# First raw-Bass version of an RK4 neuron scan fused with a routed and shared FFN, pipelined across five engines by hand-placed semaphores

A Trainium2 kernel in raw Bass, reviewed for correctness before it was run.

## The reference

~~~python
import numpy as np
import jax
import jax.numpy as jnp
def _softmax(x, axis=-1):
    return jax.nn.softmax(x, axis=axis)
def _gelu(x):
    return jax.nn.gelu(x, approximate=True)
def _silu(x):
    return jax.nn.silu(x)
def _sigmoid(x):
    return jax.nn.sigmoid(x)
def _layernorm(x, axis=-1, eps=1e-05):
    m = jnp.mean(x, axis=axis, keepdims=True)
    v = jnp.var(x, axis=axis, keepdims=True)
    return (x - m) / jnp.sqrt(v + eps)
def _scatter_add(tgt, idx, src, axis=0):
    return tgt.at[idx].add(src)
def _segment_sum(src, seg, n):
    return jax.ops.segment_sum(src, seg, n)
kernel_name = 'mk_adaln_ffn_d1_seqx_r8_b13512'
def setup_inputs(seed: int=0):
    np.random.seed(seed)
    _w = jnp.asarray
    def _rec_inputs():
        import jax
        import jax.numpy as jnp
        _rk = jax.random.key(seed)
        x = 8.748e-05 + 1 * jax.random.normal(jax.random.fold_in(_rk, 1), (32, 32, 256), jnp.float32)
        _lenS = 32 - jax.random.randint(jax.random.fold_in(_rk, 7), (32,), 0, max(1, 32 // 4) + 1, jnp.int32)
        _lenS2 = 32 - jax.random.randint(jax.random.fold_in(_rk, 8), (32,), 0, max(1, 32 // 4) + 1, jnp.int32)
        cond_2048 = -9.80646e-05 + 1.00041 * jax.random.normal(jax.random.fold_in(_rk, 11), (32, 256), jnp.float32)
        return (x, cond_2048)
    x, cond_2048 = _rec_inputs()
    def _L0_cond_setup():
        import jax, jax.numpy as jnp
        import numpy as np
        DT = 0.01
        EPSILON = 0.08
        ALPHA = 0.7
        BETA = 0.8
        CLAMP = 20.0
        B, T, N = (32, 128, 256)
        def _derivative(q, p, drive, coupling, bias):
            i_couple = jnp.tanh(q) @ coupling.T
            dq = q - q ** 3 / 3.0 - p + drive + i_couple + bias
            dp = EPSILON * (q + ALPHA - BETA * p)
            return (dq, dp)
        def _rk4_step(q, p, drive, coupling, bias):
            dq1, dp1 = _derivative(q, p, drive, coupling, bias)
            dq2, dp2 = _derivative(q + 0.5 * DT * dq1, p + 0.5 * DT * dp1, drive, coupling, bias)
            dq3, dp3 = _derivative(q + 0.5 * DT * dq2, p + 0.5 * DT * dp2, drive, coupling, bias)
            dq4, dp4 = _derivative(q + DT * dq3, p + DT * dp3, drive, coupling, bias)
            q_next = q + DT / 6.0 * (dq1 + 2 * dq2 + 2 * dq3 + dq4)
            p_next = p + DT / 6.0 * (dp1 + 2 * dp2 + 2 * dp3 + dp4)
            q_next = jnp.clip(q_next, -CLAMP, CLAMP)
            p_next = jnp.clip(p_next, -CLAMP, CLAMP)
            return (q_next, p_next)
        key = jax.random.key(seed)
        k1, k2, k3, k4 = jax.random.split(key, 4)
        return {'q0': jax.random.normal(k1, (B, N), dtype=jnp.float32), 'p0': jax.random.normal(k2, (B, N), dtype=jnp.float32), 'input_drive_seq': jax.random.normal(k3, (B, T, N), dtype=jnp.float32), 'coupling': jax.random.normal(k4, (N, N), dtype=jnp.float32) * 0.01, 'bias': jnp.zeros((N,), dtype=jnp.float32)}
    _L0_cond_all = _L0_cond_setup()
    _L0_cond_in = {k: v for k, v in _L0_cond_all.items() if k in ('coupling', 'bias')}
    del _L0_cond_all
    def _L0_ffn_setup():
        import jax, jax.numpy as jnp
        import numpy as np
        B, S, H = (1, 128, 256)
        E = 32
        K = 4
        I = 96
        SI = 512
        WSCALE = 0.02
        key = jax.random.key(seed)
        ks = jax.random.split(key, 8)
        inp = {'hidden_states': jax.random.normal(ks[0], (B, S, H), jnp.float32), 'router_w': jax.random.normal(ks[1], (H, E), jnp.float32) * WSCALE, 'w_gate': jax.random.normal(ks[2], (E, H, I), jnp.float32) * WSCALE, 'w_up': jax.random.normal(ks[3], (E, H, I), jnp.float32) * WSCALE, 'w_down': jax.random.normal(ks[4], (E, I, H), jnp.float32) * WSCALE, 'ws_gate': jax.random.normal(ks[5], (H, SI), jnp.float32) * WSCALE, 'ws_up': jax.random.normal(ks[6], (H, SI), jnp.float32) * WSCALE, 'ws_down': jax.random.normal(ks[7], (SI, H), jnp.float32) * WSCALE}
        return inp
    _L0_ffn_all = _L0_ffn_setup()
    _L0_ffn_in = {k: v for k, v in _L0_ffn_all.items() if k in ('router_w', 'w_gate', 'w_up', 'w_down', 'ws_gate', 'ws_up', 'ws_down')}
    del _L0_ffn_all
    return {'x': x, 'cond_2048': cond_2048, 'L0_cond_coupling': _L0_cond_in['coupling'], 'L0_cond_bias': _L0_cond_in['bias'], 'L0_ffn_router_w': _L0_ffn_in['router_w'], 'L0_ffn_w_gate': _L0_ffn_in['w_gate'], 'L0_ffn_w_up': _L0_ffn_in['w_up'], 'L0_ffn_w_down': _L0_ffn_in['w_down'], 'L0_ffn_ws_gate': _L0_ffn_in['ws_gate'], 'L0_ffn_ws_up': _L0_ffn_in['ws_up'], 'L0_ffn_ws_down': _L0_ffn_in['ws_down']}
def reference(x, cond_2048, L0_cond_coupling, L0_cond_bias, L0_ffn_router_w, L0_ffn_w_gate, L0_ffn_w_up, L0_ffn_w_down, L0_ffn_ws_gate, L0_ffn_ws_up, L0_ffn_ws_down):
    import jax
    import jax.numpy as jnp
    def _L0_cond_ref(q0, p0, input_drive_seq, coupling, bias):
        import jax, jax.numpy as jnp
        import numpy as np
        DT = 0.01
        EPSILON = 0.08
        ALPHA = 0.7
        BETA = 0.8
        CLAMP = 20.0
        B, T, N = (32, 128, 256)
        def _derivative(q, p, drive, coupling, bias):
            i_couple = jnp.tanh(q) @ coupling.T
            dq = q - q ** 3 / 3.0 - p + drive + i_couple + bias
            dp = EPSILON * (q + ALPHA - BETA * p)
            return (dq, dp)
        def _rk4_step(q, p, drive, coupling, bias):
            dq1, dp1 = _derivative(q, p, drive, coupling, bias)
            dq2, dp2 = _derivative(q + 0.5 * DT * dq1, p + 0.5 * DT * dp1, drive, coupling, bias)
            dq3, dp3 = _derivative(q + 0.5 * DT * dq2, p + 0.5 * DT * dp2, drive, coupling, bias)
            dq4, dp4 = _derivative(q + DT * dq3, p + DT * dp3, drive, coupling, bias)
            q_next = q + DT / 6.0 * (dq1 + 2 * dq2 + 2 * dq3 + dq4)
            p_next = p + DT / 6.0 * (dp1 + 2 * dp2 + 2 * dp3 + dp4)
            q_next = jnp.clip(q_next, -CLAMP, CLAMP)
            p_next = jnp.clip(p_next, -CLAMP, CLAMP)
            return (q_next, p_next)
        drive_tbn = jnp.swapaxes(input_drive_seq, 0, 1)
        def scan_fn(carry, drive):
            q, p = carry
            q, p = _rk4_step(q, p, drive, coupling, bias)
            return ((q, p), q)
        (_, _), q_trace_tbn = jax.lax.scan(scan_fn, (q0, p0), drive_tbn)
        return jnp.swapaxes(q_trace_tbn, 0, 1)
    def _L0_ffn_ref(hidden_states, router_w, w_gate, w_up, w_down, ws_gate, ws_up, ws_down):
        import jax, jax.numpy as jnp
        import numpy as np
        B, S, H = (1, 128, 256)
        E = 32
        K = 4
        I = 96
        SI = 512
        WSCALE = 0.02
        b, s, h = hidden_states.shape
        x = hidden_states.reshape(-1, h)
        T = x.shape[0]
        shared = jax.nn.silu(x @ ws_gate) * (x @ ws_up) @ ws_down
        logits = x @ router_w
        probs = jax.nn.softmax(logits.astype(jnp.float32), axis=-1)
        topw, topi = jax.lax.top_k(probs, K)
        topw = topw / jnp.sum(topw, axis=-1, keepdims=True)
        topw = topw.astype(hidden_states.dtype)
        combine = jnp.zeros((T, E), hidden_states.dtype).at[jnp.arange(T)[:, None], topi].add(topw)
        g = jnp.einsum('th,ehi->eti', x, w_gate)
        u = jnp.einsum('th,ehi->eti', x, w_up)
        hmid = jax.nn.silu(g) * u
        routed = jnp.einsum('eti,te,eih->th', hmid, combine, w_down)
        return (shared + routed).reshape(b, s, h)
    x = x + _L0_ffn_ref(_L0_cond_ref(cond_2048, cond_2048, x, L0_cond_coupling, L0_cond_bias), L0_ffn_router_w, L0_ffn_w_gate, L0_ffn_w_up, L0_ffn_w_down, L0_ffn_ws_gate, L0_ffn_ws_up, L0_ffn_ws_down)
    return x
_drawn_inputs = setup_inputs
def setup_inputs(seed=0):
    import zlib
    import numpy as np
    out = dict(_drawn_inputs(seed))
    spreads = {'L0_cond_bias': (0.0, 0.8)}
    factors = {'cond_2048': 2.973,
     'L0_cond_coupling': 8.0,
     'L0_ffn_router_w': 8.0,
     'L0_ffn_w_gate': 8.0,
     'L0_ffn_w_up': 8.0,
     'L0_ffn_w_down': 8.0,
     'L0_ffn_ws_gate': 3.049,
     'L0_ffn_ws_up': 2.955,
     'L0_ffn_ws_down': 3.012}
    for name, (base, spread) in spreads.items():
        noise = np.random.default_rng([zlib.crc32(name.encode()), seed]).standard_normal(out[name].shape)
        drawn = base * np.exp(spread * noise) if base else spread * noise
        out[name] = jnp.asarray(drawn.astype(out[name].dtype))
    for name, factor in factors.items():
        out[name] = (out[name] * factor).astype(out[name].dtype)
    return out
~~~

## The kernel

A first version; none has passed the check yet.

The kernel integrates the 32-step FitzHugh–Nagumo scan with the features on partitions, and runs the mixture-of-experts FFN one chunk of four time steps behind it. Matmul operands of the FFN are split into fp16 high and low parts to keep near-fp32 accuracy, and routing uses top-8, match-replace and a tanh-based exponential. Recovery `p` is stored shifted by ALPHA/BETA, and drive, bias and shift are folded into one pre-scaled term. Each compute engine runs its own `Fori` over chunks 2 to 7, and counters scaled by the chunk number order the hand-offs in it.

~~~python
import concourse.bass as bass
from concourse import mybir
from contextlib import ExitStack
F32 = mybir.dt.float32
F16 = mybir.dt.float16
ALU = mybir.AluOpType
ACT = mybir.ActivationFunctionType
P = 128
B, T, H = 32, 32, 256
E, I, SI, TOPK = 32, 96, 512, 4
NH = H // P
SPC = P // B
NC = T // SPC
SW = NH * B
GT = 4
GC = GT * P
NG = (E * I + SI) // GC
NGR = E * I // GC
UW = 8 * I
NU = E // 8 + 1
NCONV = 3 * NH * NU
HID = NG * GC
STG = 4 * SPC
DT, EPS, ALPHA, BETA, CLAMP = 0.01, 0.08, 0.7, 0.8, 20.0
CQ = [DT / 2, DT / 2, DT, DT / 6]
CP = [v * EPS for v in CQ]
CPSUM = [DT / 6 * EPS * w for w in (1, 2, 2, 1)]
PSHIFT = ALPHA / BETA
WSCALE = 16.0
CSCALE = 1024.0
HSCALE = 1.0 / (WSCALE * CSCALE * 16.0)
LOW = -1.0e30
HIGH = 1.0e30
def build(nc, x, cond, coupling, bias, router_w, w_gate, w_up, w_down, ws_gate, ws_up, ws_down, out):
    ctx = ExitStack()
    with ctx:
        def sb(name, shape, dt=F32):
            return ctx.enter_context(nc.sbuf_tensor(name, shape, dt))
        def pb(name, shape, dt=F32):
            return ctx.enter_context(nc.psum_tensor(name, shape, dt))
        def sem(name):
            return ctx.enter_context(nc.semaphore(name))
        x_tok = sb("x_tok", [P, NC, H])
        drive = sb("drive", [P, NC, NH, SPC, B])
        bias_col = sb("bias_col", [P, NH])
        bias_dt = sb("bias_dt", [P, NH])
        cond_row = sb("cond_row", [B, H])
        coup_row = sb("coup_row", [P, NH, H])
        coupT = sb("coupT", [P, NH, H])
        router = sb("router", [P, NH, E])
        identf = sb("identf", [P, P])
        ident16 = sb("ident16", [P, P], F16)
        selector = sb("selector", [P, HID], F16)
        q_new = sb("q_new", [P, NH, SPC, B])
        q_raw = sb("q_raw", [P, NH, B])
        q_hi = sb("q_hi", [P, NH, SPC, B], F16)
        q_lo = sb("q_lo", [P, NH, SPC, B], F16)
        tok_hi = sb("tok_hi", [P, NH, SPC * B], F16)
        tok_lo = sb("tok_lo", [P, NH, SPC * B], F16)
        y = sb("y", [P, 3, NH, B])
        th = sb("th", [P, NH, B])
        sq = sb("sq", [P, NH, B])
        cubic = sb("cubic", [P, NH, B])
        base = sb("base", [P, NH, B])
        base3 = sb("base3", [P, NH, B])
        qdp = sb("qdp", [P, NH, B])
        qd_half = sb("qd_half", [P, NH, B])
        qd_full = sb("qd_full", [P, NH, B])
        dq = sb("dq", [P, 3, NH, B])
        dsum = sb("dsum", [P, 4, NH, B])
        slope = sb("slope", [P, NH, B])
        pk = sb("pk", [P, 4, NH, B])
        pacc = sb("pacc", [P, 4, NH, B])
        stage_g = sb("stage_g", [P, 2, NH, UW])
        stage_u = sb("stage_u", [P, 2, NH, UW])
        stage_d = sb("stage_d", [P, 2, UW // P, H])
        wg_hi = sb("wg_hi", [P, NH, HID], F16)
        wg_lo = sb("wg_lo", [P, NH, HID], F16)
        wu_hi = sb("wu_hi", [P, NH, HID], F16)
        wu_lo = sb("wu_lo", [P, NH, HID], F16)
        wd_hi = sb("wd_hi", [P, HID // P, H], F16)
        wd_lo = sb("wd_lo", [P, HID // P, H], F16)
        silu = sb("silu", [P, 2, GC])
        gu = sb("gu", [P, 2, GC])
        hid = sb("hid", [P, 2, GC])
        hid_hi = sb("hid_hi", [P, NG, GC], F16)
        hid_lo = sb("hid_lo", [P, NG, GC], F16)
        logit = sb("logit", [P, E + TOPK])
        top8 = sb("top8", [P, 8])
        half_max = sb("half_max", [P, 1])
        tz = sb("tz", [P, E])
        ez_den = sb("ez_den", [P, E])
        ez_rec = sb("ez_rec", [P, E])
        ez = sb("ez", [P, E])
        marked = sb("marked", [P, E + TOPK])
        ez_top = sb("ez_top", [P, E])
        ez_sum = sb("ez_sum", [P, 1])
        ez_inv = sb("ez_inv", [P, 1])
        comb = sb("comb", [P, E])
        comb16 = sb("comb16", [P, P], F16)
        combT = sb("combT", [P, P], F16)
        part = sb("part", [P, H])
        res = sb("res", [P, NC, H])
        ps_gate = [pb(f"ps_gate{i}", [P, GC]) for i in range(2)]
        ps_up = [pb(f"ps_up{i}", [P, GC]) for i in range(2)]
        ps_comb = pb("ps_comb", [P, GC])
        ps_out = pb("ps_out", [P, 2 * H])
        ps_scan = pb("ps_scan", [P, GC])
        ps_misc = pb("ps_misc", [P, GC])
        ps_logit = ps_misc[:, 0:E]
        ps_combT = ps_misc[:, P:P + P // 2].bitcast(F16)
        ps_coupled = ps_scan[:, 0:SW].rearrange("p (n b) -> p n b", n=NH)
        cond_in, bias_in, coup_in, router_in = sem("cond_in"), sem("bias_in"), sem("coup_in"), sem("router_in")
        x0_in, x_in = sem("x0_in"), sem("x_in")
        w_in = [[sem(f"w{kind}_in{u}") for kind in "gud"] for u in range(NU)]
        zeroed, ident_ok, consts_ok, sel_ok = sem("zeroed"), sem("ident_ok"), sem("consts_ok"), sem("sel_ok")
        coup_mm, coup_ok, cond_mm = sem("coup_mm"), sem("coup_ok"), sem("cond_mm")
        bias_ok, xT_mm, drive_ok = sem("bias_ok"), sem("xT_mm"), sem("drive_ok")
        w_hi_ok, w_lo_ok = sem("w_hi_ok"), sem("w_lo_ok")
        y_ok, p_ok, th_ok, coupled = sem("y_ok"), sem("p_ok"), sem("th_ok"), sem("coupled")
        sq_ok, qd_ok, dq_ok, dsum_ok = sem("sq_ok"), sem("qd_ok"), sem("dq_ok"), sem("dsum_ok")
        slope_ok, cubic_ok, qdp_ok, base_ok, base3_ok, pacc_ok, raw_ok = (
            sem("slope_ok"), sem("cubic_ok"), sem("qdp_ok"), sem("base_ok"), sem("base3_ok"), sem("pacc_ok"),
            sem("raw_ok"))
        qhi_ok, qlo_ok, tok_ok = sem("qhi_ok"), sem("qlo_ok"), sem("tok_ok")
        gate_mm, up_mm, comb_mm, down_mm = sem("gate_mm"), sem("up_mm"), sem("comb_mm"), sem("down_mm")
        silu_ok, gu_ok, hid_ok, hhi_ok, hlo_ok = (
            sem("silu_ok"), sem("gu_ok"), sem("hid_ok"), sem("hhi_ok"), sem("hlo_ok"))
        logit_mm, logit_ok, half_ok, tz_ok = sem("logit_mm"), sem("logit_ok"), sem("half_ok"), sem("tz_ok")
        route_step, comb_hi_ok, comb_lo_ok = sem("route_step"), sem("comb_hi_ok"), sem("comb_lo_ok")
        combT_mm, combT_ok = sem("combT_mm"), sem("combT_ok")
        part_ok, res_ok, out_sent = sem("part_ok"), sem("res_ok"), sem("out_sent")
        def first(c):
            return isinstance(c, int) and c == 0
        def arg(s, k):
            return q_new[:, :, (s - 1) % SPC, :] if k == 0 else y[:, k - 1, :, :]
        def pieces_for(g):
            return 3 * NH * min(NU, ((g + 1) * GC - 1) // UW + 1)
        def weight_piece(u, kind, n):
            width = UW if u < NU - 1 else SI
            if kind < 2:
                cols = slice(u * UW, u * UW + width)
                hi, lo = ((wg_hi, wg_lo), (wu_hi, wu_lo))[kind]
                return (stage_g, stage_u)[kind][:, u % 2, n, 0:width], hi[:, n, cols], lo[:, n, cols]
            half = width // P // NH
            tiles = slice(u * UW // P + n * half, u * UW // P + (n + 1) * half)
            return stage_d[:, u % 2, n * half:(n + 1) * half, :], wd_hi[:, tiles, :], wd_lo[:, tiles, :]
        PIECES_0 = [[i - 1] if i >= 1 else [] for i in range(STG + 1)]
        PIECES_1 = [[STG + i] if STG + i < NCONV else [] for i in range(STG + 1)]
        NO_PIECES = [[]] * (STG + 1)
        def ps_xT(c, n):
            bank = (ps_gate[1], ps_up[0], ps_up[1], ps_comb)[c % 4]
            return bank[:, n * P:(n + 1) * P]
        def units_of(g):
            def tiles(kind, group):
                return [(kind, group, t) for t in range(GT)]
            down = tiles("down", (g - 2) % NG)
            if g == 0:
                return tiles("gate", g) + tiles("up", g) + down
            if g == 1:
                return tiles("gate", g) + [("comb", 0, 0)] + tiles("up", g) + [("comb", g, 0)] + down
            return tiles("gate", g) + tiles("up", g) + [("comb", g, 0)] + down
        UNITS = [u for g in range(NG) for u in units_of(g)]
        def slot_of(kind, g):
            last = max(i for i, u in enumerate(UNITS) if u[:2] == (kind, g))
            return last * STG // len(UNITS) + 1
        block = ctx.enter_context(nc.Block())
        @block.sync
        def _(sp):
            steps = x.rearrange("b (c s) h -> s b c h", s=SPC)
            sp.dma_start(cond_row[:, :], cond).then_inc(cond_in, 16)
            sp.dma_start(coup_row[:, :, :], coupling.rearrange("(n p) k -> p n k", p=P)).then_inc(coup_in, 16)
            sp.dma_start(bias_col[:, :], bias.rearrange("(n p) -> p n", p=P),
                         allow_slow_non_contiguous=True).then_inc(bias_in, 16)
            for s in range(SPC):
                sp.dma_start(x_tok[s * B:(s + 1) * B, 0, :], steps[s, :, 0, :]).then_inc(x0_in, 16)
            for u in range(NU):
                if u >= 2:
                    sp.wait_ge(w_hi_ok, 3 * NH * (u - 1))
                    sp.wait_ge(w_lo_ok, 3 * NH * (u - 1))
                routed = u < NU - 1
                for kind, (dst, w, ws) in enumerate(((stage_g, w_gate, ws_gate), (stage_u, w_up, ws_up))):
                    for n in range(NH):
                        if routed:
                            sp.dma_start(dst[:, u % 2, n, :].rearrange("p (e i) -> p e i", i=I),
                                         w[8 * u:8 * u + 8, n * P:(n + 1) * P, :].rearrange("e p i -> p e i"))\
                                .then_inc(w_in[u][kind], 16)
                        else:
                            sp.dma_start(dst[:, u % 2, n, 0:SI], ws[n * P:(n + 1) * P, :]).then_inc(w_in[u][kind], 16)
                wd = w_down.rearrange("e i h -> (e i) h")[u * UW:(u + 1) * UW, :] if routed else ws_down
                tiles = wd.shape[0] // P
                sp.dma_start(stage_d[:, u % 2, 0:tiles, :], wd.rearrange("(t p) h -> p t h", p=P))\
                    .then_inc(w_in[u][2], 16)
                if u == 0:
                    for s in range(SPC):
                        sp.dma_start(x_tok[s * B:(s + 1) * B, 1:NC, :], steps[s, :, 1:NC, :]).then_inc(x_in, 16)
                    sp.dma_start(router[:, :, :], router_w.rearrange("(n p) e -> p n e", p=P)).then_inc(router_in, 16)
            outs = out.rearrange("b (c s) h -> c s b h", s=SPC)
            for c in range(NC):
                sp.wait_ge(res_ok, c + 1)
                for s in range(SPC):
                    sp.dma_start(outs[c, s], res[s * B:(s + 1) * B, c, :]).then_inc(out_sent, 16)
            sp.wait_ge(out_sent, 16 * NC * SPC)
        @block.gpsimd
        def _(pool):
            nc.gpsimd.memset(identf[:, :], 0.0).then_inc(zeroed, 1)
            nc.gpsimd.memset(ident16[:, :], 0.0).then_inc(zeroed, 1)
            pool.wait_ge(zeroed, 2)
            for m in (identf, ident16):
                nc.gpsimd.affine_select(out=m[:, :], in_=m[:, :], compare_op=ALU.not_equal, fill=1.0, base=0,
                                        pattern=[[-1, P]], channel_multiplier=1).then_inc(ident_ok, 1)
            def sums(c, s, k):
                n, done = c * STG + 4 * s + k, c * SPC + s
                q, d = arg(s, 0), drive[:, c, :, s, :]
                pool.wait_ge(y_ok, n + 1)
                nc.gpsimd.tensor_tensor(sq[:, :, :], arg(s, k), arg(s, k), ALU.mult).then_inc(sq_ok, 1)
                if k == 0:
                    nc.gpsimd.tensor_tensor(qd_half[:, :, :], q, d, ALU.add).then_inc(qd_ok, 1)
                    pool.wait_ge(qd_ok, 2 * done + 1)
                    nc.gpsimd.tensor_tensor(qd_full[:, :, :], qd_half[:, :, :], d, ALU.add).then_inc(qd_ok, 1)
                    return
                nc.gpsimd.tensor_tensor(dq[:, k - 1, :, :], arg(s, k), q, ALU.subtract).then_inc(dq_ok, 1)
                pool.wait_ge(dq_ok, 3 * done + k)
                if k == 1:
                    nc.gpsimd.tensor_tensor(dsum[:, 0, :, :], dq[:, 0, :, :], d, ALU.add).then_inc(dsum_ok, 1)
                elif k == 2:
                    for i in range(2):
                        pool.wait_ge(dsum_ok, 4 * done + i + 1)
                        nc.gpsimd.tensor_tensor(dsum[:, i + 1, :, :], dsum[:, i, :, :], dq[:, 1, :, :], ALU.add)\
                            .then_inc(dsum_ok, 1)
                else:
                    pool.wait_ge(dsum_ok, 4 * done + 3)
                    nc.gpsimd.tensor_tensor(dsum[:, 3, :, :], dsum[:, 2, :, :], dq[:, 2, :, :], ALU.add)\
                        .then_inc(dsum_ok, 1)
            def q_low(c, s):
                n = c * SPC + s + 1
                pool.wait_ge(y_ok, 4 * n + 1)
                pool.wait_ge(qhi_ok, n)
                if s == 0 and not first(c):
                    pool.wait_ge(tok_ok, 2 * c)
                nc.gpsimd.tensor_tensor(q_lo[:, :, s, :], q_new[:, :, s, :], q_hi[:, :, s, :], ALU.subtract)\
                    .then_inc(qlo_ok, 1)
            def hidden_low(f, g):
                pool.wait_ge(hid_ok, NG * f + g + 1)
                pool.wait_ge(hhi_ok, NG * f + g + 1)
                if not first(f):
                    pool.wait_ge(down_mm, NG * (f - 1) + g + 1)
                nc.gpsimd.tensor_tensor(hid_lo[:, g, :], hid[:, g % 2, :], hid_hi[:, g, :], ALU.subtract)\
                    .then_inc(hlo_ok, 1)
            def chunk(c, scan, ffn):
                if isinstance(c, int) and c < 2:
                    pool.wait_ge(drive_ok, NH * (1 if c == 0 else NC))
                for i in range(STG + 1):
                    s, k = i // 4, i % 4
                    if scan and k == 0 and s > 0:
                        if i < STG:
                            sums(c, s, k)
                        q_low(c, s - 1)
                    elif scan:
                        sums(c, s, k)
                    for g in range(NG):
                        if ffn and slot_of("comb", g) == i:
                            hidden_low(c - 1, g)
            nc.gpsimd.memset(comb16[:, :], 0.0).then_inc(zeroed, 1)
            nc.gpsimd.memset(logit[:, :], LOW).then_inc(consts_ok, 1)
            pool.wait_ge(zeroed, 3)
            nc.gpsimd.memset(comb16[:, 2 * E:2 * E + 1], CSCALE).then_inc(consts_ok, 1)
            nc.gpsimd.memset(selector[:, :], 1.0).then_inc(zeroed, 1)
            pool.wait_ge(zeroed, 4)
            cuts = 0
            for row, first_unit, per_row, width in ((0, 0, I, I), (E, 0, I, I), (2 * E, E * I, HID, SI)):
                rows = selector[row:row + E, :]
                nc.gpsimd.affine_select(out=rows, in_=rows, compare_op=ALU.is_ge, fill=0.0, base=-first_unit,
                                        pattern=[[1, HID]], channel_multiplier=-per_row).then_inc(sel_ok, 1)
                cuts += 1
                pool.wait_ge(sel_ok, cuts)
                nc.gpsimd.affine_select(out=rows, in_=rows, compare_op=ALU.is_ge, fill=0.0,
                                        base=first_unit + width - 1, pattern=[[-1, HID]],
                                        channel_multiplier=per_row).then_inc(sel_ok, 1)
                cuts += 1
                pool.wait_ge(sel_ok, cuts)
            nc.gpsimd.memset(selector[3 * E:P, :], 0.0).then_inc(sel_ok, 1)
            chunk(0, True, False)
            chunk(1, True, True)
            with pool.Fori(2, NC) as c:
                chunk(c, True, True)
            chunk(NC, False, True)
        @block.scalar
        def _(act):
            act.wait_ge(bias_in, 16)
            nc.scalar.activation(bias_dt[:, :], bias_col[:, :], ACT.Copy, scale=DT / 2, bias=-PSHIFT * DT / 2)\
                .then_inc(bias_ok, 1)
            act.wait_ge(bias_ok, 1)
            def drive_of(c):
                act.wait_ge(xT_mm, c + 1)
                for n in range(NH):
                    nc.scalar.activation(drive[:, c, n, :, :], ps_xT(c, n).rearrange("p (s b) -> p s b", b=B),
                                         ACT.Identity, scale=DT / 2, bias=bias_dt[:, n:n + 1]).then_inc(drive_ok, 1)
            def tanh(c, s, k):
                act.wait_ge(y_ok, c * STG + 4 * s + k + 1)
                nc.scalar.activation(th[:, :, :], arg(s, k), ACT.Tanh).then_inc(th_ok, 1)
            def q_high(c, s):
                act.wait_ge(y_ok, 4 * (c * SPC + s + 1) + 1)
                if s == 0 and not first(c):
                    act.wait_ge(tok_ok, 2 * c)
                nc.scalar.activation(q_hi[:, :, s, :], q_new[:, :, s, :], ACT.Copy).then_inc(qhi_ok, 1)
            def split_high(piece):
                u, kind, n = piece // (3 * NH), piece // NH % 3, piece % NH
                if n == 0:
                    act.wait_ge(w_in[u][kind], 16 if kind == 2 else 16 * NH)
                src, hi, _ = weight_piece(u, kind, n)
                nc.scalar.activation(hi, src, ACT.Copy, scale=WSCALE).then_inc(w_hi_ok, 1)
            def silu_of(f, g):
                act.wait_ge(gate_mm, NG * f + g + 1)
                if g >= 2:
                    act.wait_ge(gu_ok, NG * f + g - 1)
                elif not first(f):
                    act.wait_ge(gu_ok, NG * f)
                nc.scalar.activation(silu[:, g % 2, :], ps_gate[g % 2][:, :], ACT.Silu, scale=1 / WSCALE)\
                    .then_inc(silu_ok, 1)
            def hidden_high(f, g):
                act.wait_ge(hid_ok, NG * f + g + 1)
                if not first(f):
                    act.wait_ge(down_mm, NG * (f - 1) + g + 1)
                nc.scalar.activation(hid_hi[:, g, :], hid[:, g % 2, :], ACT.Copy).then_inc(hhi_ok, 1)
            def route_tanh(f):
                act.wait_ge(half_ok, f + 1)
                nc.scalar.activation(tz[:, :], logit[:, 0:E], ACT.Tanh, scale=0.5, bias=half_max[:, 0:1])\
                    .then_inc(tz_ok, 1)
            def chunk(c, scan, ffn, pieces):
                for i in range(STG + 1):
                    s, k = i // 4, i % 4
                    if scan and i < STG:
                        tanh(c, s, k)
                    if scan and k == 0 and s > 0:
                        q_high(c, s - 1)
                    if ffn and i == 1:
                        route_tanh(c - 1)
                    for piece in pieces[i]:
                        split_high(piece)
                    if scan and not ffn and i % 2 == 0 and i // 2 + 1 < NC:
                        drive_of(i // 2 + 1)
                    for g in range(NG):
                        if ffn and slot_of("gate", g) == i:
                            silu_of(c - 1, g)
                        if ffn and slot_of("comb", g) == i:
                            hidden_high(c - 1, g)
            drive_of(0)
            chunk(0, True, False, PIECES_0)
            chunk(1, True, True, PIECES_1)
            with act.Fori(2, NC) as c:
                chunk(c, True, True, NO_PIECES)
            chunk(NC, False, True, NO_PIECES)
        @block.vector
        def _(dve):
            stt, tt, ts = nc.vector.scalar_tensor_tensor, nc.vector.tensor_tensor, nc.vector.tensor_scalar
            dve.wait_ge(coup_mm, 1)
            nc.vector.tensor_copy(coupT[:, :, :], ps_gate[0][:, :].rearrange("p (n m) -> p n m", n=NH))\
                .then_inc(coup_ok, 1)
            dve.wait_ge(cond_mm, 1)
            c0 = ps_coupled
            nc.vector.tensor_copy(q_new[:, :, SPC - 1, :], c0).then_inc(y_ok, 1)
            ts(pk[:, 0, :, :], c0, -PSHIFT, None, ALU.add).then_inc(p_ok, 1)
            def before_coupling(c, s, k):
                n, done = c * STG + 4 * s + k, c * SPC + s
                yk, q = arg(s, k), arg(s, 0)
                dve.wait_ge(y_ok, n + 1)
                dve.wait_ge(p_ok, n + 1)
                stt(out=slope[:, :, :], in0=pk[:, k, :, :], scalar=-BETA, in1=yk, op0=ALU.mult, op1=ALU.add)\
                    .then_inc(slope_ok, 1)
                dve.wait_ge(sq_ok, n + 1)
                stt(out=cubic[:, :, :], in0=sq[:, :, :], scalar=-3.0, in1=yk, op0=ALU.add, op1=ALU.mult)\
                    .then_inc(cubic_ok, 1)
                if k < 3:
                    dve.wait_ge(qd_ok, 2 * done + (1 if k < 2 else 2))
                qd = (qd_half, qd_half, qd_full)[k][:, :, :] if k < 3 else q
                stt(out=qdp[:, :, :], in0=pk[:, k, :, :], scalar=-CQ[k], in1=qd, op0=ALU.mult, op1=ALU.add)\
                    .then_inc(qdp_ok, 1)
                dve.wait_ge(slope_ok, n + 1)
                if k < 3:
                    stt(out=pk[:, k + 1, :, :], in0=slope[:, :, :], scalar=CP[k], in1=pk[:, 0, :, :],
                        op0=ALU.mult, op1=ALU.add).then_inc(p_ok, 1)
                if k > 0:
                    dve.wait_ge(pacc_ok, 4 * done + k)
                stt(out=pacc[:, k, :, :], in0=slope[:, :, :], scalar=CPSUM[k],
                    in1=pacc[:, k - 1, :, :] if k > 0 else pk[:, 0, :, :],
                    op0=ALU.mult, op1=ALU.add).then_inc(pacc_ok, 1)
                dve.wait_ge(cubic_ok, n + 1)
                dve.wait_ge(qdp_ok, n + 1)
                stt(out=base[:, :, :], in0=cubic[:, :, :], scalar=-CQ[k] / 3, in1=qdp[:, :, :],
                    op0=ALU.mult, op1=ALU.add).then_inc(base_ok, 1)
                dve.wait_ge(base_ok, n + 1)
                if k == 3:
                    dve.wait_ge(dsum_ok, 4 * (done + 1))
                    stt(out=base3[:, :, :], in0=dsum[:, 3, :, :], scalar=1 / 3, in1=base[:, :, :],
                        op0=ALU.mult, op1=ALU.add).then_inc(base3_ok, 1)
                    dve.wait_ge(pacc_ok, 4 * (done + 1))
                    ts(pk[:, 0, :, :], pacc[:, 3, :, :], CLAMP - PSHIFT, -CLAMP - PSHIFT, ALU.min, ALU.max)\
                        .then_inc(p_ok, 1)
                    dve.wait_ge(base3_ok, done + 1)
            def after_coupling(c, s, k):
                n, done = c * STG + 4 * s + k, c * SPC + s
                dve.wait_ge(coupled, n + 1)
                if k < 3:
                    stt(out=y[:, k, :, :], in0=ps_coupled, scalar=CQ[k], in1=base[:, :, :],
                        op0=ALU.mult, op1=ALU.add).then_inc(y_ok, 1)
                    return
                stt(out=q_raw[:, :, :], in0=ps_coupled, scalar=CQ[3], in1=base3[:, :, :],
                    op0=ALU.mult, op1=ALU.add).then_inc(raw_ok, 1)
                dve.wait_ge(raw_ok, done + 1)
                if s == 0 and not first(c):
                    dve.wait_ge(logit_mm, c)
                ts(q_new[:, :, s, :], q_raw[:, :, :], CLAMP, -CLAMP, ALU.min, ALU.max).then_inc(y_ok, 1)
            def copy_chunk(c):
                if not first(c):
                    dve.wait_ge(up_mm, NG * c)
                dve.wait_ge(qhi_ok, SPC * (c + 1))
                nc.vector.tensor_copy(tok_hi[:, :, :], q_hi[:, :, :, :].rearrange("p n s b -> p n (s b)"))\
                    .then_inc(tok_ok, 1)
                dve.wait_ge(qlo_ok, SPC * (c + 1))
                nc.vector.tensor_copy(tok_lo[:, :, :], q_lo[:, :, :, :].rearrange("p n s b -> p n (s b)"))\
                    .then_inc(tok_ok, 1)
            def split_low(piece):
                u, kind, n = piece // (3 * NH), piece // NH % 3, piece % NH
                dve.wait_ge(w_hi_ok, piece + 1)
                src, hi, lo = weight_piece(u, kind, n)
                stt(out=lo, in0=src, scalar=WSCALE, in1=hi, op0=ALU.mult, op1=ALU.subtract).then_inc(w_lo_ok, 1)
            LINKS = 10
            def route_pick(f):
                r = LINKS * f
                dve.wait_ge(logit_mm, f + 1)
                if first(f):
                    dve.wait_ge(consts_ok, 2)
                nc.vector.tensor_copy(logit[:, 0:E], ps_logit).then_inc(route_step, 1)
                dve.wait_ge(route_step, r + 1)
                nc.vector.max(out=top8[:, :], in_=logit[:, 0:E]).then_inc(route_step, 1)
                dve.wait_ge(route_step, r + 2)
                ts(half_max[:, :], top8[:, 0:1], -0.5, None, ALU.mult).then_inc(half_ok, 1)
                nc.vector.memset(top8[:, TOPK:8], LOW).then_inc(route_step, 1)
                dve.wait_ge(route_step, r + 3)
                dve.wait_ge(half_ok, f + 1)
                nc.vector.match_replace(out=marked[:, :], in_to_replace=top8[:, :], in_values=logit[:, :],
                                        imm_value=HIGH).then_inc(route_step, 1)
            def route_weights(f):
                r = LINKS * f
                dve.wait_ge(tz_ok, f + 1)
                ts(ez_den[:, :], tz[:, :], -1.0, 1.0, ALU.mult, ALU.add).then_inc(route_step, 1)
                dve.wait_ge(route_step, r + 5)
                nc.vector.reciprocal(ez_rec[:, :], ez_den[:, :]).then_inc(route_step, 1)
                dve.wait_ge(route_step, r + 6)
                stt(out=ez[:, :], in0=tz[:, :], scalar=1.0, in1=ez_rec[:, :], op0=ALU.add, op1=ALU.mult)\
                    .then_inc(route_step, 1)
                dve.wait_ge(route_step, r + 7)
                stt(out=ez_top[:, :], in0=marked[:, 0:E], scalar=HIGH, in1=ez[:, :], op0=ALU.is_ge, op1=ALU.mult,
                    accum_out=ez_sum[:, :]).then_inc(route_step, 1)
                dve.wait_ge(route_step, r + 8)
                nc.vector.reciprocal(ez_inv[:, :], ez_sum[:, :]).then_inc(route_step, 1)
                dve.wait_ge(route_step, r + 9)
                ts(comb[:, :], ez_top[:, :], ez_inv[:, 0:1], CSCALE, ALU.mult, ALU.mult).then_inc(route_step, 1)
            def route_split(f):
                dve.wait_ge(route_step, LINKS * (f + 1))
                if not first(f):
                    dve.wait_ge(combT_mm, f)
                nc.vector.tensor_copy(comb16[:, 0:E], comb[:, :]).then_inc(comb_hi_ok, 1)
                dve.wait_ge(comb_hi_ok, f + 1)
                tt(comb16[:, E:2 * E], comb[:, :], comb16[:, 0:E], ALU.subtract).then_inc(comb_lo_ok, 1)
            def route_transposed(f):
                dve.wait_ge(combT_mm, f + 1)
                if not first(f):
                    dve.wait_ge(comb_mm, NG * f)
                nc.vector.tensor_copy(combT[:, :], ps_combT).then_inc(combT_ok, 1)
            def gate_times_up(f, g):
                dve.wait_ge(silu_ok, NG * f + g + 1)
                dve.wait_ge(up_mm, NG * f + g + 1)
                tt(gu[:, g % 2, :], ps_up[g % 2][:, :], silu[:, g % 2, :], ALU.mult).then_inc(gu_ok, 1)
            def times_routing(f, g):
                dve.wait_ge(gu_ok, NG * f + g + 1)
                dve.wait_ge(comb_mm, NG * f + g + 1)
                if g >= 2:
                    dve.wait_ge(hlo_ok, NG * f + g - 1)
                elif not first(f):
                    dve.wait_ge(hlo_ok, NG * f)
                stt(out=hid[:, g % 2, :], in0=ps_comb[:, :], scalar=HSCALE, in1=gu[:, g % 2, :],
                    op0=ALU.mult, op1=ALU.mult).then_inc(hid_ok, 1)
            def finish(f):
                dve.wait_ge(down_mm, NG * (f + 1))
                if first(f):
                    dve.wait_ge(x0_in, 16 * SPC)
                    dve.wait_ge(x_in, 16 * SPC)
                tt(part[:, :], ps_out[:, H:2 * H], x_tok[:, f, :], ALU.add).then_inc(part_ok, 1)
                dve.wait_ge(part_ok, f + 1)
                tt(res[:, f, :], ps_out[:, 0:H], part[:, :], ALU.add).then_inc(res_ok, 1)
            def chunk(c, scan, ffn, pieces, finish_before=True):
                for i in range(STG + 1):
                    s, k = i // 4, i % 4
                    if scan and i < STG:
                        before_coupling(c, s, k)
                    for piece in pieces[i]:
                        split_low(piece)
                    for g in range(NG):
                        if ffn and slot_of("up", g) == i:
                            gate_times_up(c - 1, g)
                        if ffn and slot_of("comb", g) == i:
                            times_routing(c - 1, g)
                    if ffn and finish_before and i == slot_of("down", NG - 1):
                        finish(c - 2)
                    if scan and i < STG:
                        after_coupling(c, s, k)
                    if ffn and i == 0:
                        route_pick(c - 1)
                    if ffn and i == 1:
                        route_weights(c - 1)
                        route_split(c - 1)
                    if ffn and i == 2:
                        route_transposed(c - 1)
                if scan:
                    copy_chunk(c)
            chunk(0, True, False, PIECES_0)
            chunk(1, True, True, PIECES_1, finish_before=False)
            with dve.Fori(2, NC) as c:
                chunk(c, True, True, NO_PIECES)
            chunk(NC, False, True, NO_PIECES)
            finish(NC - 1)
        @block.tensor
        def _(pe):
            mm = nc.tensor.matmul
            def x_transposed(c):
                if c == 0:
                    pe.wait_ge(x0_in, 16 * SPC)
                elif c == 1:
                    pe.wait_ge(x_in, 16 * SPC)
                if c >= 4:
                    pe.wait_ge(drive_ok, NH * (c - 3))
                for n in range(NH):
                    last = nc.tensor.transpose(ps_xT(c, n), x_tok[:, c, n * P:(n + 1) * P], identf[:, :])
                last.then_inc(xT_mm, 1)
            def couple(c, s, k):
                pe.wait_ge(th_ok, c * STG + 4 * s + k + 1)
                for m in range(NH):
                    for n in range(NH):
                        last = mm(ps_scan[:, m * B:(m + 1) * B], coupT[:, n, m * P:(m + 1) * P], th[:, n, :],
                                  start=(n == 0), stop=(n == NH - 1))
                last.then_inc(coupled, 1)
            def project(ps, hi, lo, col, t):
                for n in range(NH):
                    w_hi, w_lo = hi[:, n, col:col + P], lo[:, n, col:col + P]
                    out_t = ps[:, t * P:(t + 1) * P]
                    mm(out_t, w_hi, tok_hi[:, n, :], start=(n == 0), stop=False)
                    mm(out_t, w_hi, tok_lo[:, n, :], start=False, stop=False)
                    last = mm(out_t, w_lo, tok_hi[:, n, :], start=False, stop=(n == NH - 1))
                return last
            def unit(f, kind, g, t, weights_new):
                n, col = NG * f + g, g * GC + t * P
                if kind == "gate":
                    if t == 0:
                        if g == 0:
                            pe.wait_ge(tok_ok, 2 * (f + 1))
                        if weights_new:
                            pe.wait_ge(w_lo_ok, pieces_for(g))
                        if g >= 2:
                            pe.wait_ge(silu_ok, n - 1)
                        elif g == 0 and not first(f):
                            pe.wait_ge(silu_ok, n)
                    last = project(ps_gate[g % 2], wg_hi, wg_lo, col, t)
                    if t == GT - 1:
                        last.then_inc(gate_mm, 1)
                elif kind == "up":
                    if t == 0:
                        if g >= 2:
                            pe.wait_ge(gu_ok, n - 1)
                        elif g == 0 and not first(f):
                            pe.wait_ge(gu_ok, n)
                    last = project(ps_up[g % 2], wu_hi, wu_lo, col, t)
                    if t == GT - 1:
                        last.then_inc(up_mm, 1)
                elif kind == "comb":
                    if g == 0:
                        pe.wait_ge(combT_ok, f + 1)
                    if g > 0 or not first(f):
                        pe.wait_ge(hid_ok, n)
                    for t in range(GT):
                        last = mm(ps_comb[:, t * P:(t + 1) * P], selector[:, col + t * P:col + (t + 1) * P],
                                  combT[:, :], start=True, stop=True)
                    last.then_inc(comb_mm, 1)
                else:
                    if t == 0:
                        pe.wait_ge(hlo_ok, n + 1)
                        if g == 0 and not first(f):
                            pe.wait_ge(res_ok, f)
                    cross = dict(start=False, stop=(g == NG - 1 and t == GT - 1))
                    tile = g * GT + t
                    h_hi, h_lo = hid_hi[:, g, t * P:(t + 1) * P], hid_lo[:, g, t * P:(t + 1) * P]
                    mm(ps_out[:, 0:H], h_hi, wd_hi[:, tile, :], start=(g == 0 and t == 0), **{"stop": cross["stop"]},
                       skip_group_check=True)
                    mm(ps_out[:, H:2 * H], h_hi, wd_lo[:, tile, :], skip_group_check=True, **cross)
                    last = mm(ps_out[:, H:2 * H], h_lo, wd_hi[:, tile, :], skip_group_check=True, **cross)
                    if t == GT - 1:
                        last.then_inc(down_mm, 1)
            def logits(f):
                for n in range(NH):
                    last = mm(ps_logit, q_new[:, n, :, :].rearrange("p s b -> p (s b)"), router[:, n, :],
                              start=(n == 0), stop=(n == NH - 1))
                last.then_inc(logit_mm, 1)
            def route_transpose(f):
                pe.wait_ge(comb_lo_ok, f + 1)
                nc.tensor.transpose(ps_combT, comb16[:, :], ident16[:, :]).then_inc(combT_mm, 1)
            def chunk(c, scan, ffn, weights_new=False, down_before=True):
                if ffn:
                    if weights_new:
                        pe.wait_ge(router_in, 16)
                        pe.wait_ge(sel_ok, 7)
                        pe.wait_ge(drive_ok, NH * NC)
                    pe.wait_ge(y_ok, c * STG + 1)
                    logits(c - 1)
                for i in range(STG):
                    s, k = i // 4, i % 4
                    if scan:
                        couple(c, s, k)
                    if ffn and i == 2:
                        route_transpose(c - 1)
                    if scan and not ffn and i % 2 == 0 and i // 2 + 1 < NC:
                        x_transposed(i // 2 + 1)
                    if ffn:
                        for j, (kind, g, t) in enumerate(UNITS):
                            if j * STG // len(UNITS) == i:
                                if kind == "down" and j < 2 * len(UNITS) // NG:
                                    if down_before:
                                        unit(c - 2, kind, g, t, False)
                                else:
                                    unit(c - 1, kind, g, t, weights_new)
            pe.wait_ge(ident_ok, 2)
            pe.wait_ge(coup_in, 16)
            for n in range(NH):
                for m in range(NH):
                    last = nc.tensor.transpose(ps_gate[0][:, n * H + m * P:n * H + (m + 1) * P],
                                               coup_row[:, m, n * P:(n + 1) * P], identf[:, :])
            last.then_inc(coup_mm, 1)
            pe.wait_ge(cond_in, 16)
            for n in range(NH):
                last = nc.tensor.transpose(ps_scan[:, n * B:(n + 1) * B], cond_row[:, n * P:(n + 1) * P],
                                           identf[0:B, 0:B])
            last.then_inc(cond_mm, 1)
            x_transposed(0)
            pe.wait_ge(coup_ok, 1)
            chunk(0, True, False)
            chunk(1, True, True, weights_new=True, down_before=False)
            with pe.Fori(2, NC) as c:
                chunk(c, True, True)
            chunk(NC, False, True)
            for g in (NG - 2, NG - 1):
                for t in range(GT):
                    unit(NC - 1, "down", g, t, False)
_INS = ["x", "cond_2048", "L0_cond_coupling", "L0_cond_bias", "L0_ffn_router_w", "L0_ffn_w_gate", "L0_ffn_w_up",
        "L0_ffn_w_down", "L0_ffn_ws_gate", "L0_ffn_ws_up", "L0_ffn_ws_down"]
_OUTS = [((B, T, H), "float32")]
def kernel(**inputs):
    import numpy as _np
    import concourse.bacc as _bacc
    from concourse import mybir as _mybir
    from concourse.bass_utils import run_bass_kernel_spmd as _run
    nc = _bacc.Bacc("TRN2", target_bir_lowering=False, num_devices=1)
    arrays, args = {}, []
    for name in _INS:
        a = _np.ascontiguousarray(inputs[name])
        arrays[f"in_{name}_dram"] = a
        args.append(nc.dram_tensor(f"in_{name}_dram", a.shape, _mybir.dt.from_np(a.dtype), kind="ExternalInput").ap())
    for i, (shape, dtype) in enumerate(_OUTS):
        dt = _mybir.dt.from_np(_np.dtype(dtype))
        args.append(nc.dram_tensor(f"out_{i}_dram", shape, dt, kind="ExternalOutput").ap())
    build(nc, *args)
    r = _run(nc, [arrays], core_ids=[0])
    return r.results[0]["out_0_dram"]
~~~

## The check

The check is the build for the chip, then a run in the instruction-level simulator with its race detector on. The run must end, and the outputs must be finite and agree with the reference within bounds. The ways it can end:

A. it passes
B. a data race: two accesses to the same memory (SBUF, PSUM or DRAM) that nothing orders, a PSUM bank conflict among them
C. a semaphore race: a wait that different increments can meet, or an increment or clear that is not ordered with a wait and can change what the wait sees
D. deadlock or hang: instructions wait on each other for ever, whether the build finds the cycle, the simulator stops, or the run times out
E. NaN or inf turns up in an output or on the way
F. wrong values: finite, but they differ from the reference by more than the check allows
G. a read of memory that was never written or still holds another tile's data, or an access out of bounds
H. the build refuses the kernel: no space, an operand or instruction that the hardware rules do not allow, or a check of the builder such as low-precision accumulation
I. the chip stops the program with an error

## The review, before the run

**Space.** SBUF comes to about 195 KiB per partition, under the usable 208 KiB. There are eight PSUM tensors of one bank each and about 72 semaphores.

**Scan algebra.** `slope`, `cubic`, `qdp`, `base` and `dsum` reproduce RK4. `dsum[3]` is (y1−q)+2(y2−q)+(y3−q)+d, and a third of it is right because `d` carries DT/2. The `p` clamp is shifted consistently.

**Scan semaphores, steady state.** `y_ok` and `p_ok` start at 1 and gain 4 per step, matching `n + 1`. `qd_ok` gains 2, `dq_ok` 3, and `dsum_ok` and `pacc_ok` 4 per step, all matching. `ps_scan` is rewritten by `couple(n+1)` only after `th_ok`, which follows `y_ok`. The instruction that raises `y_ok` either reads `ps_coupled` itself or follows the `raw_ok` wait. The steady state is closed.

**Scan start.** Two DVE instructions read the transposed condition in `ps_scan`:
- `tensor_copy(q_new[:, :, SPC - 1, :], c0).then_inc(y_ok, 1)`
- `ts(pk[:, 0, :, :], c0, -PSHIFT, None, ALU.add).then_inc(p_ok, 1)`

The next writer of those columns is PE in `couple(0, 0, 0)`. It waits for `coup_ok` 1, raised before both reads, and for `th_ok` 1. The first tanh waits only for `y_ok` 1, which the first read raises. `p_ok` is waited on by DVE alone. PE's other waits up to there (`ident_ok`, `coup_in`, `cond_in`, `x0_in`) say nothing about the second read.

So the chain is copy → tanh → matmul, with the `ts` outside it. The read of `ps_scan[:, 0:64]` and the matmul write to the same bytes and bank are unordered. In time the read probably wins, since a tanh lies between, but no semaphore says so. The Trainium skill's PSUM page warns that a TensorE write and a VectorE read of one bank must be kept apart by semaphore. This is the least trustworthy place.

**FFN schedule.** `UNITS` has 91 entries. Comb slots are 3, 4, 6, 9, 11, 13, 16, and up slots are 2, 4, 6, 9, 11, 13, 15. Each DVE slot needs PE units from an earlier stage. `comb1` in PE stage 3 needs hid 0, which DVE makes before `after_coupling` of stage 3. `finish` at stage 5 follows down 6 in stages 3–4, and down 0 at stage 6 waits for `res_ok`. No cycle was found, and the scan-free last chunk also drains.

**Weights.** There are 30 pieces: 16 in chunk 0 and 14 in chunk 1. Gate 6 needs 30 and is issued in PE stage 13; DVE makes piece 29 before the coupling result of that stage. Staging reuse waits for `3 * NH * (u - 1)` on both split counters.

**Buffer reuse.** `tok_hi` and `tok_lo` wait for `up_mm`. `q_hi` and `q_lo` wait for `tok_ok`. `q_new` waits for `logit_mm`. `hid` waits for `hlo_ok`, which implies `hhi_ok`. `combT` waits for `comb_mm`. The transpose banks wait for `drive_ok`.

**`finish` in the loop.** `first(c - 2)` is false for a register, so the `x0_in` and `x_in` waits are never emitted. PE waited for both, and `down_mm` carries that order to DVE, so it is safe.

**PSUM accumulation.** In `ps_out` only the first matmul of the left half has `start`. It clears the bits of the whole bank, so the first matmul on the right half overwrites.

**DMA counts.** `w_in`, `x0_in`, `x_in` and `out_sent` are awaited at their full totals.

**Routing numerics.** The denominator 1 − tanh lies in [1, 2]. `is_ge` HIGH holds, because both sides are the fp32 of the same 1e30. The four LOW fillers match only the four padding columns. HSCALE cancels 16·1024 and leaves 1/16, which the down weights restore.

**Residual build risk.** Register expressions in `wait_ge`, `accum_out` on `scalar_tensor_tensor`, and the fp16 `bitcast` of PSUM could be refused, though none looks illegal.

Chances: A 0.17, B 0.61, C 0.03, D 0.03, E 0.02, F 0.04, G 0.02, H 0.07, I 0.01.

Forecast: B

## The result

The version failed with a data race.

~~~text
PsumBankConflict: PSUM bank conflict (core 0): PE WRITE(ps_scan) and the earlier DVE READ(ps_scan) both use PSUM bank 6, partitions 0-31, and nothing orders them: the earlier instruction is DVE instruction #3 and engine PE is only synchronized with DVE instructions through #2. Two engines may not access one 2048-byte PSUM bank within the same 32-partition quadrant at the same time, reads included and whether or not their bytes overlap (here partitions 0-127 on DVE and 0-127 on PE): the bank is one single-ported RAM per partition and the hardware does not arbitrate. On trn2 the NEFF runs to completion and NRT reports TRAINIUM_NC_ERROR_TYPE_PSUM_COLLISION (NRT_EXEC_COMPLETED_WITH_ERR, code 1004), a colliding read can return corrupted data and a colliding Activation or DVE write is mostly dropped; measured for every pairing of a PE write, an Activation read or write and a DVE read or write in one block, clean across quadrants and across banks. Order the two with a semaphore wait, or put them on different banks. (neuron-cc's scheduler fences such pairs, in a pass concourse does not run; Tile serializes the accesses to each PSUM bank.)
Prior Instruction I-1198 : DVE TensorScalarPtr out=[dt.float32@pk_set:[[256, 128], [1, 64]]] in=[dt.float32@ps_scan_set:[[512, 128], [1, 64]], -0.8749999999999999] op0=AluOpType.add reverse0=False op1=AluOpType.bypass reverse1=False apply_transpose=False is_tensor_scalar_addr=False is_scalar_tensor_tensor=False is_tensor_tensor_scan=False negate_second_output=False  update:S[p_ok]++1
Current Instruction I-2564 :  PE Matmult wait:S[th_ok]>=1 out=[dt.float32@ps_scan_set:[[512, 128], [1, 32]]] in=[dt.float32@th_set:[[64, 128], [1, 32]], dt.float32@coupT_set:[[512, 128], [1, 128]]] start_tensor_calc=True stop_tensor_calc=False tile_size=(128, 128) tile_position=(0, 0) 
~~~

## The repair

A later version passed the same check. Against the failing version:

~~~diff
--- before.py
+++ after.py
@@ -31,7 +31,7 @@
 HSCALE = 1.0 / (WSCALE * CSCALE * 16.0)
 LOW = -1.0e30
 HIGH = 1.0e30
-def build(nc, x, cond, coupling, bias, router_w, w_gate, w_up, w_down, ws_gate, ws_up, ws_down, out):
+def build(nc, x, cond, coupling, bias, router_w, w_gate, w_up, w_down, ws_gate, ws_up, ws_down, unit_of, out):
     ctx = ExitStack()
     with ctx:
         def sb(name, shape, dt=F32):
@@ -42,6 +42,7 @@
             return ctx.enter_context(nc.semaphore(name))
         x_tok = sb("x_tok", [P, NC, H])
         drive = sb("drive", [P, NC, NH, SPC, B])
+        drive_now = sb("drive_now", [P, NH, SPC, B])
         bias_col = sb("bias_col", [P, NH])
         bias_dt = sb("bias_dt", [P, NH])
         cond_row = sb("cond_row", [B, H])
@@ -113,9 +114,10 @@
         cond_in, bias_in, coup_in, router_in = sem("cond_in"), sem("bias_in"), sem("coup_in"), sem("router_in")
         x0_in, x_in = sem("x0_in"), sem("x_in")
         w_in = [[sem(f"w{kind}_in{u}") for kind in "gud"] for u in range(NU)]
-        zeroed, ident_ok, consts_ok, sel_ok = sem("zeroed"), sem("ident_ok"), sem("consts_ok"), sem("sel_ok")
+        zeroed, ident_ok, consts_ok, sel_in = sem("zeroed"), sem("ident_ok"), sem("consts_ok"), sem("sel_in")
         coup_mm, coup_ok, cond_mm = sem("coup_mm"), sem("coup_ok"), sem("cond_mm")
         bias_ok, xT_mm, drive_ok = sem("bias_ok"), sem("xT_mm"), sem("drive_ok")
+        drive_now_ok = sem("drive_now_ok")
         w_hi_ok, w_lo_ok = sem("w_hi_ok"), sem("w_lo_ok")
         y_ok, p_ok, th_ok, coupled = sem("y_ok"), sem("p_ok"), sem("th_ok"), sem("coupled")
         sq_ok, qd_ok, dq_ok, dsum_ok = sem("sq_ok"), sem("qd_ok"), sem("dq_ok"), sem("dsum_ok")
@@ -192,6 +194,7 @@
                 sp.dma_start(stage_d[:, u % 2, 0:tiles, :], wd.rearrange("(t p) h -> p t h", p=P))\
                     .then_inc(w_in[u][2], 16)
                 if u == 0:
+                    sp.dma_start(selector[:, :], unit_of).then_inc(sel_in, 16)
                     for s in range(SPC):
                         sp.dma_start(x_tok[s * B:(s + 1) * B, 1:NC, :], steps[s, :, 1:NC, :]).then_inc(x_in, 16)
                     sp.dma_start(router[:, :, :], router_w.rearrange("(n p) e -> p n e", p=P)).then_inc(router_in, 16)
@@ -211,10 +214,12 @@
                                         pattern=[[-1, P]], channel_multiplier=1).then_inc(ident_ok, 1)
             def sums(c, s, k):
                 n, done = c * STG + 4 * s + k, c * SPC + s
-                q, d = arg(s, 0), drive[:, c, :, s, :]
+                q, d = arg(s, 0), drive_now[:, :, s, :]
                 pool.wait_ge(y_ok, n + 1)
                 nc.gpsimd.tensor_tensor(sq[:, :, :], arg(s, k), arg(s, k), ALU.mult).then_inc(sq_ok, 1)
                 if k == 0:
+                    if s == 0:
+                        pool.wait_ge(drive_now_ok, c + 1)
                     nc.gpsimd.tensor_tensor(qd_half[:, :, :], q, d, ALU.add).then_inc(qd_ok, 1)
                     pool.wait_ge(qd_ok, 2 * done + 1)
                     nc.gpsimd.tensor_tensor(qd_full[:, :, :], qd_half[:, :, :], d, ALU.add).then_inc(qd_ok, 1)
@@ -248,8 +253,6 @@
                 nc.gpsimd.tensor_tensor(hid_lo[:, g, :], hid[:, g % 2, :], hid_hi[:, g, :], ALU.subtract)\
                     .then_inc(hlo_ok, 1)
             def chunk(c, scan, ffn):
-                if isinstance(c, int) and c < 2:
-                    pool.wait_ge(drive_ok, NH * (1 if c == 0 else NC))
                 for i in range(STG + 1):
                     s, k = i // 4, i % 4
                     if scan and k == 0 and s > 0:
@@ -265,21 +268,6 @@
             nc.gpsimd.memset(logit[:, :], LOW).then_inc(consts_ok, 1)
             pool.wait_ge(zeroed, 3)
             nc.gpsimd.memset(comb16[:, 2 * E:2 * E + 1], CSCALE).then_inc(consts_ok, 1)
-            nc.gpsimd.memset(selector[:, :], 1.0).then_inc(zeroed, 1)
-            pool.wait_ge(zeroed, 4)
-            cuts = 0
-            for row, first_unit, per_row, width in ((0, 0, I, I), (E, 0, I, I), (2 * E, E * I, HID, SI)):
-                rows = selector[row:row + E, :]
-                nc.gpsimd.affine_select(out=rows, in_=rows, compare_op=ALU.is_ge, fill=0.0, base=-first_unit,
-                                        pattern=[[1, HID]], channel_multiplier=-per_row).then_inc(sel_ok, 1)
-                cuts += 1
-                pool.wait_ge(sel_ok, cuts)
-                nc.gpsimd.affine_select(out=rows, in_=rows, compare_op=ALU.is_ge, fill=0.0,
-                                        base=first_unit + width - 1, pattern=[[-1, HID]],
-                                        channel_multiplier=per_row).then_inc(sel_ok, 1)
-                cuts += 1
-                pool.wait_ge(sel_ok, cuts)
-            nc.gpsimd.memset(selector[3 * E:P, :], 0.0).then_inc(sel_ok, 1)
             chunk(0, True, False)
             chunk(1, True, True)
             with pool.Fori(2, NC) as c:
@@ -432,13 +420,11 @@
                 if first(f):
                     dve.wait_ge(consts_ok, 2)
                 nc.vector.tensor_copy(logit[:, 0:E], ps_logit).then_inc(route_step, 1)
-                dve.wait_ge(route_step, r + 1)
-                nc.vector.max(out=top8[:, :], in_=logit[:, 0:E]).then_inc(route_step, 1)
+                nc.vector.max(out=top8[:, :], in_=ps_logit).then_inc(route_step, 1)
                 dve.wait_ge(route_step, r + 2)
-                ts(half_max[:, :], top8[:, 0:1], -0.5, None, ALU.mult).then_inc(half_ok, 1)
                 nc.vector.memset(top8[:, TOPK:8], LOW).then_inc(route_step, 1)
                 dve.wait_ge(route_step, r + 3)
-                dve.wait_ge(half_ok, f + 1)
+                ts(half_max[:, :], top8[:, 0:1], -0.5, None, ALU.mult).then_inc(half_ok, 1)
                 nc.vector.match_replace(out=marked[:, :], in_to_replace=top8[:, :], in_values=logit[:, :],
                                         imm_value=HIGH).then_inc(route_step, 1)
             def route_weights(f):
@@ -491,6 +477,12 @@
                 dve.wait_ge(part_ok, f + 1)
                 tt(res[:, f, :], ps_out[:, 0:H], part[:, :], ALU.add).then_inc(res_ok, 1)
             def chunk(c, scan, ffn, pieces, finish_before=True):
+                if scan:
+                    if isinstance(c, int):
+                        dve.wait_ge(drive_ok, NH * (1 if c == 0 else NC))
+                    if not first(c):
+                        dve.wait_ge(dsum_ok, 4 * SPC * c)
+                    nc.vector.tensor_copy(drive_now[:, :, :, :], drive[:, c, :, :, :]).then_inc(drive_now_ok, 1)
                 for i in range(STG + 1):
                     s, k = i // 4, i % 4
                     if scan and i < STG:
@@ -608,7 +600,7 @@
                 if ffn:
                     if weights_new:
                         pe.wait_ge(router_in, 16)
-                        pe.wait_ge(sel_ok, 7)
+                        pe.wait_ge(sel_in, 16)
                         pe.wait_ge(drive_ok, NH * NC)
                     pe.wait_ge(y_ok, c * STG + 1)
                     logits(c - 1)
@@ -642,6 +634,7 @@
             last.then_inc(cond_mm, 1)
             x_transposed(0)
             pe.wait_ge(coup_ok, 1)
+            pe.wait_ge(p_ok, 1)
             chunk(0, True, False)
             chunk(1, True, True, weights_new=True, down_before=False)
             with pe.Fori(2, NC) as c:
@@ -664,6 +657,12 @@
         a = _np.ascontiguousarray(inputs[name])
         arrays[f"in_{name}_dram"] = a
         args.append(nc.dram_tensor(f"in_{name}_dram", a.shape, _mybir.dt.from_np(a.dtype), kind="ExternalInput").ap())
+    unit_of = _np.zeros((P, HID), _np.float16)
+    for e in range(E):
+        unit_of[[e, E + e], e * I:(e + 1) * I] = 1
+    unit_of[2 * E, E * I:] = 1
+    arrays["unit_of_dram"] = unit_of
+    args.append(nc.dram_tensor("unit_of_dram", unit_of.shape, F16, kind="ExternalInput").ap())
     for i, (shape, dtype) in enumerate(_OUTS):
         dt = _mybir.dt.from_np(_np.dtype(dtype))
         args.append(nc.dram_tensor(f"out_{i}_dram", shape, dt, kind="ExternalOutput").ap())
~~~

## Which parts matter

Each of these was run through the same check:

- only the part of the repair at lines 251 to 282 (from `if isinstance(c, int) and c < 2:`) of the failing version: failed with a data race ("RaceCondition: Single-core race (core 0) / READ(drive) without proper synchronization with prior op WRITE(drive) which is Activation instruction #2, but this READ is only synchronized with Activation instructions through #0. / Prior Instruction I-757 : ACT Activation wait:S[xT_mm]>=1 out=[dt.float32@drive_set:[[2048, 128], [1, 128]]] in=[dt.float32@ps_gate1_set:[[512, 128], [1, 128]], dt.float32@bias_dt_set:[[2, 128], [1, 1]], 0.005, 0] func=ActivationFunctionType.Identity  update:S[drive_ok]++1")
- the repair without its part at lines 214 to 218 (from `q, d = arg(s, 0), drive[:, c, :, s, :]`) of the failing version: failed with a data race ("RaceCondition: Single-core race (core 0) / READ(drive) without proper synchronization with prior op WRITE(drive) which is Activation instruction #2, but this READ is only synchronized with Activation instructions through #0. / Prior Instruction I-758 : ACT Activation wait:S[xT_mm]>=1 out=[dt.float32@drive_set:[[2048, 128], [1, 128]]] in=[dt.float32@ps_gate1_set:[[512, 128], [1, 128]], dt.float32@bias_dt_set:[[2, 128], [1, 1]], 0.005, 0] func=ActivationFunctionType.Identity  update:S[drive_ok]++1")
- the repair without its part at lines 435 to 494 (from `dve.wait_ge(route_step, r + 1)`) of the failing version: deadlocked ("DeadlockException: Deadlock detected! / simulate(): machine quiescent with 62 timeline(s) still parked — deadlock: /   core 0 I-1170: parked on SemWait { wait: SyncWait { sync_type: semaphore, id: 139, ant_name: Some("qd_ok"), wait_mode: sem_ge_imm, wait_value: Some(1), wait_reg: None }, receive_overhead_ns: 7 }")

## Why

**The fault.** DVE opens with three instructions. They are the copy into `coupT` (#1), `nc.vector.tensor_copy(q_new[:, :, SPC - 1, :], c0).then_inc(y_ok, 1)` (#2) and `ts(pk[:, 0, :, :], c0, -PSHIFT, None, ALU.add).then_inc(p_ok, 1)` (#3). Both #2 and #3 read `ps_scan`, the seventh PSUM tensor allocated and so bank 6. The message's scalar -0.8749999999999999 is -PSHIFT, which identifies #3.

The next writer of that bank is the first matmul of `couple(0, 0, 0)`. It writes columns 0 to 31 of `ps_scan` and waits for `th_ok` 1. The first tanh, which raises `th_ok`, waits for `y_ok` 1, and #2 raises that. The other DVE signal PE has by then is `coup_ok`, raised by #1.

PE is therefore synchronized with DVE through #2 and no further. Instruction #3 raises only `p_ok`, and in the failing version only DVE waits on `p_ok`.

Later steps are ordered. For `k < 3`, the instruction that reads `ps_coupled` also raises `y_ok`. For `k == 3`, the clamp that raises `y_ok` first waits on `raw_ok`. Only the start has two readers of `ps_scan` with separate signals.

**What removes it.** The added `pe.wait_ge(p_ok, 1)` before `chunk(0, True, False)` removes the conflict. The next increment of `p_ok` comes after DVE's own `dve.wait_ge(p_ok, n + 1)` with `n` 0, so the value 1 can only come from #3. This is a real ordering of read before write and not a way of silencing the check. This reading rests on the code and the message: neither that line alone nor the repair without it was run.

**What has nothing to do with it.**
- The `drive_now` buffer moves the wait on `drive_ok` from Pool to DVE. The failing version already had that wait in Pool's `chunk`.
- The host-built selector with `sel_in` replaces the on-chip selector.
- The changes in `route_pick` make `max` read `ps_logit` directly, drop two waits and move the `half_max` step.

None of these touches `ps_scan`.

**What the partial runs show.** They show that the `drive_now` lines depend on each other.
- The part at 251 to 282 alone deletes `pool.wait_ge(drive_ok, NH * (1 if c == 0 else NC))` while Pool still reads `drive`, so Pool races with ACT.
- Leaving out the part at 214 to 218 has the same effect. Pool still reads `drive[:, c, :, s, :]` and has no wait of its own for it.
- Leaving out the part at 435 to 494 drops the copy that raises `drive_now_ok`. In Pool's code `pool.wait_ge(drive_now_ok, c + 1)` stands before the first `qd_ok` increment. In DVE's code the wait for `qd_ok` 1 stands in `before_coupling(0, 0, 0)`. DVE waits for Pool, and Pool waits for an increment that no instruction gives.

These are faults of the cut-up repairs and not of the failing version. In the two race runs `y_ok` 1 is the only wait on another engine before Pool's first read of `drive`, one link earlier than the matmul. Those runs therefore say nothing about `ps_scan`.

**Smallest repair, not run.** Add `pe.wait_ge(p_ok, 1)` after `pe.wait_ge(coup_ok, 1)` in the failing version and change nothing else.

**Not settled.** The evidence does not show whether that line alone passes. The failing run stopped at its first conflict, so a later fault that the other changes cure cannot be excluded.

## On a chip

It could do harm: the Trainium skill's PSUM page reports that overlapping TensorE-write and VectorE-read accesses to one bank and quadrant raise `PSUM_COLLISION` with status 1004 and mostly give wrong reads, and here the matmul would also overwrite the bytes from which `pk` starts. A tanh lies between the two accesses, so the read would probably finish first, but no semaphore guarantees it. This rests on the skill page, the tool message and the code; nothing was run on a chip.

## The review in hindsight

The review was right in both letter and place. The deciding step was to list every reader of `ps_scan` before its next writer and then follow each reader's own semaphore to PE: "So the chain is copy → tanh → matmul, with the `ts` outside it." It also checked PE's remaining waits up to that point and found that none covers the second read. The tool message confirms this exactly: PE is synchronized through DVE instruction #2, and the conflict is with #3.

The review noted that "In time the read probably wins" and did not treat that as an ordering. It also treated the start apart from the steady state, where the instruction that raises `y_ok` does cover the read. The repair adds the missing wait on `p_ok`. No claim in the review is contradicted by a run above.

## What to carry to other kernels

When two instructions read one PSUM bank and raise different semaphores, check that the next writer is ordered after each of them; a chain through the first reader's semaphore does not by itself cover a read issued after it. Check a pipeline's start-up code separately from its steady state, because the start may read a buffer in ways the loop never does. When a wait is moved to another engine through a new buffer, carry the wait, the copy and the reader's change together: the partial runs raced or deadlocked when one or more of them were missing.
